# Scatter pacing code simplified, and the engine that fills the packed place table in PSUM changed

A Trainium2 kernel in Tile, reviewed for correctness before it was run.

## The reference

~~~python
import numpy as np
import jax
import jax.numpy as jnp
def _softmax(x, axis=-1):
    return jax.nn.softmax(x, axis=axis)
def _gelu(x):
    return jax.nn.gelu(x, approximate=True)
def _silu(x):
    return jax.nn.silu(x)
def _sigmoid(x):
    return jax.nn.sigmoid(x)
def _layernorm(x, axis=-1, eps=1e-05):
    m = jnp.mean(x, axis=axis, keepdims=True)
    v = jnp.var(x, axis=axis, keepdims=True)
    return (x - m) / jnp.sqrt(v + eps)
def _scatter_add(tgt, idx, src, axis=0):
    return tgt.at[idx].add(src)
def _segment_sum(src, seg, n):
    return jax.ops.segment_sum(src, seg, n)
kernel_name = 'mk_gnn_preln_d1_gnn_r8_e6f850'
def setup_inputs(seed: int=0):
    np.random.seed(seed)
    _w = jnp.asarray
    def _rec_inputs():
        import jax
        import jax.numpy as jnp
        _gk = jax.random.key(seed)
        x = -0.000202 + 1 * jax.random.normal(jax.random.fold_in(_gk, 1), (12500, 128), jnp.float32)
        _s = jax.random.randint(jax.random.fold_in(_gk, 2), (200000,), 0, 12500, jnp.int32)
        _d = jax.random.randint(jax.random.fold_in(_gk, 3), (200000,), 0, 12500, jnp.int32)
        _loop = jnp.arange(12500, dtype=jnp.int32)
        src = jnp.concatenate([_s, _d, _loop])
        dst = jnp.concatenate([_d, _s, _loop])
        _o = jnp.argsort(dst, stable=True)
        src = src[_o]
        dst = dst[_o]
        edge_attr_20 = -8.62073e-06 + 0.999901 * jax.random.normal(jax.random.fold_in(_gk, 12), (412500, 20), jnp.float32)
        edge_weight = jax.random.uniform(jax.random.fold_in(_gk, 13), (412500,), jnp.float32, 0.0, 0.999999)
        return (x, src, dst, edge_attr_20, edge_weight)
    x, src, dst, edge_attr_20, edge_weight = _rec_inputs()
    def _L0_gnn_setup():
        import jax, jax.numpy as jnp
        import numpy as np
        N_ATOMS = 6250
        N_EDGES = 200000
        N_ATOM_BASIS = 128
        N_RBF = 20
        N_FILTERS = 128
        LOG2 = 0.6931471805599453
        def ssp(x):
            return jax.nn.softplus(x) - LOG2
        key = jax.random.key(seed)
        ks = jax.random.split(key, 16)
        x = jax.random.normal(ks[0], (N_ATOMS, N_ATOM_BASIS), dtype=jnp.float32)
        f_ij = jax.random.normal(ks[1], (N_EDGES, N_RBF), dtype=jnp.float32)
        rcut_ij = jax.random.uniform(ks[2], (N_EDGES,), dtype=jnp.float32)
        idx_i = jnp.sort(jax.random.randint(ks[3], (N_EDGES,), 0, N_ATOMS))
        idx_j = jax.random.randint(ks[4], (N_EDGES,), 0, N_ATOMS)
        s = lambda fi: 1.0 / np.sqrt(fi)
        W_in2f = jax.random.normal(ks[5], (N_ATOM_BASIS, N_FILTERS), dtype=jnp.float32) * s(N_ATOM_BASIS)
        W_f1 = jax.random.normal(ks[6], (N_RBF, N_FILTERS), dtype=jnp.float32) * s(N_RBF)
        b_f1 = jnp.zeros((N_FILTERS,), dtype=jnp.float32)
        W_f2 = jax.random.normal(ks[7], (N_FILTERS, N_FILTERS), dtype=jnp.float32) * s(N_FILTERS)
        b_f2 = jnp.zeros((N_FILTERS,), dtype=jnp.float32)
        W_o1 = jax.random.normal(ks[8], (N_FILTERS, N_ATOM_BASIS), dtype=jnp.float32) * s(N_FILTERS)
        b_o1 = jnp.zeros((N_ATOM_BASIS,), dtype=jnp.float32)
        W_o2 = jax.random.normal(ks[9], (N_ATOM_BASIS, N_ATOM_BASIS), dtype=jnp.float32) * s(N_ATOM_BASIS)
        b_o2 = jnp.zeros((N_ATOM_BASIS,), dtype=jnp.float32)
        return {'x': x, 'f_ij': f_ij, 'rcut_ij': rcut_ij, 'idx_i': idx_i, 'idx_j': idx_j, 'W_in2f': W_in2f, 'W_f1': W_f1, 'b_f1': b_f1, 'W_f2': W_f2, 'b_f2': b_f2, 'W_o1': W_o1, 'b_o1': b_o1, 'W_o2': W_o2, 'b_o2': b_o2}
    _L0_gnn_all = _L0_gnn_setup()
    _L0_gnn_in = {k: v for k, v in _L0_gnn_all.items() if k in ('W_in2f', 'W_f1', 'b_f1', 'W_f2', 'b_f2', 'W_o1', 'b_o1', 'W_o2', 'b_o2')}
    del _L0_gnn_all
    return {'x': x, 'src': src, 'dst': dst, 'edge_attr_20': edge_attr_20, 'edge_weight': edge_weight, 'L0_gnn_W_in2f': _L0_gnn_in['W_in2f'], 'L0_gnn_W_f1': _L0_gnn_in['W_f1'], 'L0_gnn_b_f1': _L0_gnn_in['b_f1'], 'L0_gnn_W_f2': _L0_gnn_in['W_f2'], 'L0_gnn_b_f2': _L0_gnn_in['b_f2'], 'L0_gnn_W_o1': _L0_gnn_in['W_o1'], 'L0_gnn_b_o1': _L0_gnn_in['b_o1'], 'L0_gnn_W_o2': _L0_gnn_in['W_o2'], 'L0_gnn_b_o2': _L0_gnn_in['b_o2']}
def reference(x, src, dst, edge_attr_20, edge_weight, L0_gnn_W_in2f, L0_gnn_W_f1, L0_gnn_b_f1, L0_gnn_W_f2, L0_gnn_b_f2, L0_gnn_W_o1, L0_gnn_b_o1, L0_gnn_W_o2, L0_gnn_b_o2):
    import jax
    import jax.numpy as jnp
    def _L0_gnn_ref(x, f_ij, rcut_ij, idx_i, idx_j, W_in2f, W_f1, b_f1, W_f2, b_f2, W_o1, b_o1, W_o2, b_o2):
        import jax, jax.numpy as jnp
        import numpy as np
        N_ATOMS = 6250
        N_EDGES = 200000
        N_ATOM_BASIS = 128
        N_RBF = 20
        N_FILTERS = 128
        LOG2 = 0.6931471805599453
        def ssp(x):
            return jax.nn.softplus(x) - LOG2
        h = x @ W_in2f
        Wij = ssp(f_ij @ W_f1 + b_f1) @ W_f2 + b_f2
        Wij = Wij * rcut_ij[:, None]
        x_ij = h[idx_j] * Wij
        agg = jax.ops.segment_sum(x_ij, idx_i, num_segments=h.shape[0])
        out = ssp(agg @ W_o1 + b_o1) @ W_o2 + b_o2
        return out
    h = jnp.maximum(_layernorm(x, axis=-1), 0.0)
    x = x + _L0_gnn_ref(h, edge_attr_20, edge_weight, src, dst, L0_gnn_W_in2f, L0_gnn_W_f1, L0_gnn_b_f1, L0_gnn_W_f2, L0_gnn_b_f2, L0_gnn_W_o1, L0_gnn_b_o1, L0_gnn_W_o2, L0_gnn_b_o2)
    return x
~~~

## The kernel before

This version gave wrong values:

~~~text
output 0 (12500, 128): relative error 3.426e-02 (under 2e-2 is asked for); farthest at (5385, 99): 1.237647533416748 for 2.5846779346466064
~~~

Parts that the change does not touch are left out, as marked.

~~~python
from contextlib import ExitStack
import concourse.bass as bass
import concourse.tile as tile
from concourse import mybir
from concourse.ap import dram_disjoint_views
from concourse.masks import make_identity
from concourse._compat import with_exitstack
F32 = mybir.dt.float32
BF16 = mybir.dt.bfloat16
F16 = mybir.dt.float16
I32 = mybir.dt.int32
AF = mybir.ActivationFunctionType
ALU = mybir.AluOpType
PSUM = bass.MemoryType.PSUM
P = 128
TG = 16
CH = 512
NCHUNK = TG * P // CH
QT = CH // P
SEGS = (88, 44, 30, 14, 14, 8, 4)
XK = 300
RW = P + 1
VIEWS = 16
BG = 8
ZR = 8
ZN = 1
WR = 42
PK = 2
HOLD = 16
BACK = 16
SINGLE = 8
UT = 6
BIG = float(1 << 11)
EPS = 1e-5
FIRST = 64
NEAR = 2 * P
# ... lines 37 to 59 left out
):
    nc = tc.nc
    N, D = x.shape
    NG = f_t.shape[0]
    RBF = w_f1.shape[0]
    NT = NG * TG
    assert D == P and src_t.shape == (P, NT)
    NTILE = ceil_div(N, P)
    SUMT = ceil_div(N + P, P)
    parts = next(n for n in range(3, SUMT + 1) if SUMT % n == 0)
    const = ctx.enter_context(tc.tile_pool(name="const", bufs=1))
    NBLK = NTILE
    NFLAG = 6 * len(SEGS) + 9
    QB = QT * NBLK
    assert sum(SEGS) == NG
    NCH = ceil_div(n_edges, CH)
    class Segment:
        def __init__(self, k):
# ... lines 78 to 93 left out
            self.cleared = self.c0 + (self.c1 - self.c0) // 2 if k == 0 else self.c0
        def tiles(self, b):
            return self.T + (self.b0 <= b < self.b1)
        def row(self, b):
            return (b * self.T + min(max(b - self.b0, 0), self.b1 - self.b0)) * P
    def sbuf(name, shape, dtype=F32):
        return const.tile(shape, dtype, name=name)
    def spread(t, n):
        return t[:, None, :].to_broadcast([t.shape[0], n, P])
    QN = QT * P
    NQ = ceil_div(N, QN)
    NC = NG * NCHUNK
    NPART = ceil_div(NC, P)
    WP = 3 * WR
# ... lines 108 to 142 left out
    ln = ctx.enter_context(tc.tile_pool(name="ln", bufs=2))
    state = ctx.enter_context(tc.tile_pool(name="state", bufs=1))
    early_room = state.tile([P, NTILE * P], F32, name="early_room", tag="agg")
# ... lines 146 to 152 left out
    NP = NC // PK
# ... lines 154 to 159 left out
    def load_x(q):
        n = min(QT, NTILE - q * QT)
        full = min(n, N // P - q * QT)
        xb = ln.tile([P, QT, P], F32, name="xb")
# ... lines 164 to 198 left out
    def relative(k):
        n = parts_c[k][1]
        d0 = ln.tile([P, 1], F32, name="d0")
# ... lines 202 to 206 left out
    def ranges(psum):
        ends = ln.tile([P, 2, NPART], F32, name="ends", bufs=1)
# ... lines 209 to 217 left out
        worst = ln.tile([P, 1], F32, name="worst_rel", bufs=1)
# ... lines 219 to 279 left out
    def make_h(q, psum):
# ... lines 281 to 286 left out
        st = ln.tile([P, QT, 6], F32, name="st")
        mv = ln.tile([P, QT, 2], F32, name="mv")
# ... lines 289 to 291 left out
        rs = ln.tile([P, QT], F32, name="rs")
# ... lines 293 to 295 left out
        ve = ln.tile([P, QT], F32, name="ve")
        nc.vector.tensor_scalar(ve[:, :n], mv[:, :n, 1], EPS, -0.5, op0=ALU.add, op1=ALU.mult)
        r2 = ln.tile([P, QT], F32, name="r2")
# ... lines 299 to 309 left out
        xT = ln.tile([P, QT, P], F32, name="xT")
# ... lines 311 to 315 left out
        hb = ln.tile([P, QT, 3, P], BF16, name="hb")
# ... lines 317 to 366 left out
    def finish(t0, n, sT, quad, psum, z, xo=None, v=None):
        pieces = x_pieces(t0, n)
        if xo is None:
            xo = quad.tile([P, QT, P], F32, name="xo", bufs=6)
# ... lines 371 to 374 left out
        a_n = quad.tile([P, CH], F32, name="a_out", tag="a", bufs=4)[:, :n * P]
        r_n = quad.tile([P, CH], F32, name="r_out", tag="r", bufs=4)[:, :n * P]
# ... lines 377 to 381 left out
        if v is None:
            v = psum.tile([P, QT, P], F32, name="v_out", tag="v", bufs=3)
# ... lines 384 to 392 left out
    def anyway(edge, quad, psum):
        none = edge.tile([P, SUMT // parts * P], F32, name="none", bufs=1)
# ... lines 395 to 398 left out
        with tc.For_i(0, NG, 1) as g:
            f = edge.tile([P, CH], F32, name="f")
# ... lines 401 to 404 left out
            for name, t in (("src", src_t), ("dst", dst_t)):
                e = edge.tile([P, TG], I32, name=name)
                nc.sync.dma_start(e, t[:, bass.ds(g * TG, TG)])
                ends.append(e)
            rcut = edge.tile([P, TG], F32, name="rcut")
            nc.sync.dma_start(rcut, rcut_t[:, bass.ds(g * TG, TG)])
            src = edge.tile([P, TG], F32, name="src_f")
            nc.vector.tensor_copy(src, ends[0])
            a = edge.tile([P, NCHUNK, CH], F32, name="a")
            r = edge.tile([P, NCHUNK, CH], F32, name="r")
            for c in range(NCHUNK):
                z = psum.tile([P, 2, CH], F32, name="z")[:, 0, :]
# ... lines 417 to 420 left out
            count = edge.tile([P, TG], F32, name="count")
            other = edge.tile([P, TG], F32, name="other")
            row = edge.tile([P, TG], I32, name="row")
            for t in range(TG):
                c, i = divmod(t, QT)
                nodes = psum.tile([P, P], F32, name="nodes")
                nc.tensor.transpose(nodes, src[:, t:t + 1].to_broadcast([P, P]), ident)
                same = quad.tile([P, P], F32, name="same")
                nc.vector.tensor_scalar(same, nodes, src[:, t:t + 1], rcut[:, t:t + 1],
                                        op0=ALU.is_equal, op1=ALU.mult)
                mark = quad.tile([P, P], F32, name="mark")
# ... lines 432 to 440 left out
                near = quad.tile([P, 3, P], BF16, name="near")
# ... lines 442 to 444 left out
                v = psum.tile([P, P], F32, name="v", bufs=3)
                nc.tensor.matmul(v, r[:, c, i * P:(i + 1) * P], wf2, start=True, stop=True)
                hg = quad.tile([P, P], F32, name="hg")
                nc.vector.tensor_add(hg, near[:, 1, :], near[:, 2, :])
                nc.vector.tensor_add(hg, hg, near[:, 0, :])
                m = quad.tile([P, P], F32, name="m")
                nc.vector.tensor_add(m, v, bf2)
                nc.vector.tensor_mul(m, m, hg)
                acc = psum.tile([P, P], F32, name="acc")
                nc.tensor.matmul(acc, same, m, start=True, stop=True)
                o = quad.tile([P, P], F32, name="o")
# ... lines 456 to 459 left out
        for t0 in range(0, NTILE, QT):
            n = min(QT, NTILE - t0)
            o = quad.tile([P, QT, P], F32, name="s_out")
            nc.sync.dma_start(o[:, :n, :], sums[t0 * P:(t0 + n) * P, :].rearrange("(c p) f -> p c f", p=P))
            tps = psum.tile([P, QT, P], F32, name="t_out", tag="nodes")
            for i in range(n):
                nc.tensor.transpose(tps[:, i, :], o[:, i, :], ident)
            sT = quad.tile([P, QT, P], F32, name="sT")
            nc.scalar.activation(sT[:, :n, :], tps[:, :n, :], AF.Copy)
            z = psum.tile([P, 2, CH], F32, name="z_out", tag="z")[:, 0, :]
            for _ in finish(t0, n, sT[:, :n, :].rearrange("p c f -> p (c f)"), quad, psum, z):
                pass
    with tc.tile_pool(name="edge", bufs=2) as edge, tc.tile_pool(
        name="quad", bufs=3
    ) as quad, tc.tile_pool(name="state_ps", bufs=1, space=PSUM) as state_ps:
        NB = 2
        SB = 8
        kept = {}
        counts = state_ps.tile([P, CH], F32, name="counts")
        free = counts[:, :QB]
        count_ps = counts[:, QB:QB + P // 2].bitcast(BF16)
        z_ps = [state_ps.tile([P, CH], F32, name=f"z{i}") for i in range(2)]
        free_v = free.rearrange("p (t b) -> p t b", b=NBLK)
        def bank(name):
            return state_ps.tile([P, QT, P], F32, name=name)
# ... lines 485 to 490 left out
        def clear(seg):
            todo = []
            def put(b, e, low):
# ... lines 494 to 496 left out
                for q in range(0, 2 * (e - b), P):
                    n = min(P, 2 * (e - b) - q)
                    for r in range(low, half - low, ZN * ZR):
                        w = min(ZN * ZR, half - low - r)
                        todo.append((
                            v[q:q + n, r * RW:(r + w) * RW].rearrange("r (k f) -> r k f", f=ZR * RW),
                            zero[:n, None, :].to_broadcast([n, w // ZR, ZR * RW])))
# ... lines 504 to 507 left out
            for b in range(full, NBLK):
                low = seg.low if b < NBLK - 1 else seg.low_last
                half = seg.tiles(b) * P // 2
                n = (half - 2 * low) // ZR
                for r in range(2):
                    r0 = seg.row(b) + r * half + low
                    todo.append((seg.views[VIEWS][r0:r0 + n * ZR, :]
                                 .rearrange("(q c) f -> q (c f)", c=ZR), zero[:n, :]))
            return todo
        puts = []
        def covered(inst, back=0):
            if len(sigs) > back:
                tc.add_manual_dep(inst.ins, sigs[-1 - back].ins.name,
                                  mybir.DependencyInfo(mybir.DependencyClass.Sync,
                                                       mybir.DependencyReason.DATA),
                                  reason="one signal of TensorE for all of a step")
            return inst
        sigs = []
        def behind(inst, k, i):
            if k - BACK >= 0:
                tc.add_manual_dep(inst.ins, puts[(k - BACK) * QT + i],
                                  mybir.DependencyInfo(mybir.DependencyClass.Sync,
                                                       mybir.DependencyReason.DATA),
                                  reason="pace of the scatters")
        class Columns:
            def __init__(self, seg, i):
                self.seg = seg
                g = seg.g0 + i * SB
                self.w = w = min(SB, ceil_div(seg.c1, NCHUNK) - g) * TG
                cols = slice(g * TG, g * TG + w)
                self.src_i = edge.tile([P, SB * TG], I32, name="src_i", bufs=3)
                nc.sync.dma_start(self.src_i[:, :w], src_t[:, cols])
                self.rcut = edge.tile([P, SB * TG], F32, name="rcut", bufs=3)
                nc.sync.dma_start(self.rcut[:, :w], rcut_t[:, cols])
                self.work = self.pieces()
            def edges(self):
                w, src_i = self.w, self.src_i
                part = edge.tile([P, SB * TG], I32, name="part")
# ... lines 546 to 548 left out
                self.blk = edge.tile([P, SB * TG], F32, name="blk", bufs=3)
# ... lines 550 to 554 left out
                self.place = edge.tile([P, SB * TG], F32, name="place", bufs=3)
                nc.vector.tensor_copy(self.place[:, :w], src_i[:, :w])
                yield
            def starts(self):
                seg, w, blk = self.seg, self.w, self.blk
                row = edge.tile([P, 2, SB * TG], F32, name="row_of")
# ... lines 561 to 572 left out
                self.start = edge.tile([P, SB * TG], F32, name="start", bufs=3)
# ... lines 574 to 590 left out
        def columns_of(seg, i):
            key = segs.index(seg), i
            if key not in all_columns:
                all_columns[key] = Columns(seg, i)
            return all_columns[key]
        class Group:
            def __init__(self, g):
                self.g = g
                self.seg = next(s for s in segs if s.g0 * NCHUNK <= g * NCHUNK < s.c1)
                self.n = min(NCHUNK, NCH - g * NCHUNK)
                if g % NB == 0:
                    f = edge.tile([P, NB, CH], F32, name="f")
# ... lines 603 to 610 left out
                self.rel = edge.tile([WP, NCHUNK, CH], BF16, name="rel", bufs=4)
# ... lines 612 to 618 left out
            def rows(self, c):
# ... lines 620 to 625 left out
                at = k // PK - heads[i].start
                if not kept.get("starts"):
                    top = tables[t][1]
                    n = next((n for n in range(1, HOLD) if at + n == shifts[i].shape[1]
                              or tables[table_of[k + n * PK]][1] != top), HOLD)
                    _, starts = nc.values_load_multi_w_load_instructions(
                        shifts[i][0:1, at:at + n], engines=[mybir.EngineType.SP],
                        min_val=0, max_val=top - WR,
                        skip_runtime_bounds_check_because="clamped to its table's rows on chip")
                    kept["starts"] = list(starts)
                start = kept["starts"].pop(0)
                self.near[c] = edge.tile([WP, P], BF16, name="near", bufs=8)
                load = nc.sync.dma_start(self.near[c], h3_t[t][bass.ds(start, WR), :]
# ... lines 639 to 646 left out
            def hidden_log(self, c, n=2):
                for k in range(c, c + n):
                    self.a[k] = quad.tile([P, CH], F32, name="a", bufs=4)
                    nc.scalar.activation(self.a[k], z_ps[k % 2], AF.Abs, bias=bf1)
                    softplus_logs(self.a[k])
            def hidden_end(self, c, n=2):
                for k in range(c, c + n):
                    self.r[k] = quad.tile([P, CH], F32, name="r", bufs=4)
                    nc.vector.scalar_tensor_tensor(self.r[k], z_ps[k % 2], nbf1, self.a.pop(k),
                                                   op0=ALU.max, op1=ALU.add)
            def blocks(self, c):
                inb = quad.tile([P, QT, NBLK], F16, name="inb")
# ... lines 659 to 663 left out
            def rank(self, c):
                seg = self.seg
                if c == 0:
                    self.top = edge.tile([P, TG], F32, name="top")
                    self.slot = edge.tile([P, TG], I32, name="slot", bufs=8)
                k = self.g * NCHUNK + c
                if k > seg.c0:
                    self.pass_on()
                kept["mm"] = nc.tensor.matmul(free, after, self.inb[c], start=k == seg.c0,
                                              stop=False, skip_group_check=True)
                kept["inb"] = self.inb[c]
            def rank_end(self, c):
# ... lines 676 to 678 left out
                k = self.g * NCHUNK + c
                if k == seg.c1 - 1:
                    later.append(self.limits(self.used(c)))
                elif k == seg.cleared - 1 and seg.cleared > seg.c0:
                    later.append(self.cleared_limits(self.used(c)))
                if c == self.n - 1 or self.g == 0:
                    w = slice(c * QT if self.g == 0 else 0, (c + 1) * QT)
                    top = self.top[:, w]
                    nc.vector.scalar_tensor_tensor(top, top, -BIG,
# ... lines 688 to 695 left out
            def used(self, c):
                used = state.tile([1, QT, NBLK], F32, name="used")
# ... lines 698 to 701 left out
            def cleared_limits(self, used):
                seg = self.seg
                self.limit(6 * len(segs), ALU.is_gt, seg.low, used[:, :, :NBLK - 1])
                yield
                self.limit(6 * len(segs) + 1, ALU.is_gt, seg.low_last, used[:, :, NBLK - 1:])
            def limits(self, used):
                seg = self.seg
                i = 6 * segs.index(seg)
                self.limit(i, ALU.is_lt, seg.low, used[:, :, :NBLK - 1])
                yield
# ... lines 712 to 716 left out
                for b0, b1 in ((0, seg.b0), (seg.b0, seg.b1), (seg.b1, NBLK)):
                    i += 1
                    if b0 < b1:
                        self.limit(i + 1, ALU.is_gt, seg.tiles(b0) * P // 2,
                                   both[:, :, 0, b0:b1])
                        yield
            def limit(self, k, op, bound, used):
                ext = state.tile([1, 1], F32, name="ext")
                nc.vector.tensor_reduce(ext, used, axis=mybir.AxisListType.XY,
                                        op=ALU.max if op == ALU.is_gt else ALU.min)
                nc.vector.tensor_scalar(bad[:, k:k + 1], ext, float(bound), None, op0=op)
            def window(self, c):
                at = quad.tile([WP, CH], BF16, name="at")
# ... lines 730 to 732 left out
            def bias(self, c):
                v = v_bank()
                nc.scalar.activation(v, spread(bf12, QT), AF.Copy)
                return v
            def value(self, c, v):
                r = self.r.pop(c)
                k = self.g * NCHUNK + c - 1
                for i in range(QT):
# ... lines 741 to 746 left out
            def pick(self, c, at, ps):
                near = self.near.pop(c)
                k = self.g * NCHUNK + c - 2
                for i in range(QT):
                    mm = nc.tensor.matmul(ps[:, i, :], at[:, i * P:(i + 1) * P], near,
                                          start=i == 0, stop=i == QT - 1, skip_group_check=True)
                    if i == 1:
                        behind(mm, k, 1 - k % 2)
                    if i == 2:
                        behind(mm, k, 3 - k % 2)
                kept["mm"] = mm
            def picked(self, c, ps):
                hg = quad.tile([P, QT, P], F32, name="hg")
                for i in range(QT):
                    j = c * QT + i
                    act = nc.scalar.activation(hg[:, i, :], ps[:, i, :], AF.Copy,
                                               scale=self.col(self.cols.rcut)[:, j:j + 1])
                    if i == 0:
                        covered(act)
                return hg
            def message(self, c, v, hg):
                o = quad.tile([P, QT, RW], F32, name="o", bufs=BACK)
                nc.vector.tensor_copy(o[:, :, P], self.col(self.cols.place)[:, c * QT:(c + 1) * QT])
                covered(nc.vector.tensor_mul(o[:, :, :P], v, hg))
                self.o[c] = o
            def scatter(self, c, tiles, after=None):
                views = self.seg.views
                o = self.o[c] if tiles[-1] < QT - 1 else self.o.pop(c)
                for i in tiles:
                    j = c * QT + i
                    put = nc.gpsimd.indirect_dma_start(
                        out=views[j % VIEWS],
                        out_offset=bass.IndirectOffsetOnAxis(ap=self.slot[:, j:j + 1], axis=0),
                        in_=o[:, i, :],
                        in_offset=None,
                    )
                    puts.append(put.ins.name)
                    if i == tiles[0] and after is not None:
                        tc.add_manual_dep(
                            put.ins, after.ins.name,
                            mybir.DependencyInfo(mybir.DependencyClass.Sync,
                                                 mybir.DependencyReason.DATA),
                            reason="pace of TensorE")
                    if i == 0 and self.g * NCHUNK + c == self.seg.cleared:
                        for name in self.seg.clears:
                            tc.add_manual_dep(
                                put.ins, name,
                                mybir.DependencyInfo(mybir.DependencyClass.Sync,
                                                     mybir.DependencyReason.DATA),
                                reason="cleared slots")
        class Collect:
            def __init__(self, seg):
                self.seg = seg
                self.units = []
                b = 0
                while b < NBLK:
                    T = seg.tiles(b)
                    n = next(n for n in (4, 2, 1) if n == 1 or n * T <= UT and b % n == 0
                             and b + n <= NBLK and seg.tiles(b + n - 1) == T)
                    k = ceil_div(T, UT)
                    cuts = [T * i // k for i in range(k + 1)]
# ... lines 808 to 810 left out
            def load(self, u):
                if u >= len(self.units):
                    return
                b, nb, t0, nt = self.units[u]
                T, r = self.seg.tiles(b), self.seg.row(b)
                m = edge.tile([P, UT, RW], F32, name="m", bufs=7)
                load = nc.sync.dma_start(
# ... lines 818 to 823 left out
            def compare(self, u, engine=nc.vector):
                _, nb, _, nt = self.units[u]
                n = nb * nt
                to = edge.tile([P, UT, P], F32, name="to", bufs=5)
                m = self.m[u]
                if engine is nc.vector:
                    nc.vector.tensor_tensor(to[:, :n, :],
                                            count_ps[:, None, :].to_broadcast([P, n, P]),
                                            m[:, :n, P:].to_broadcast([P, n, P]),
                                            op=ALU.is_equal)
                else:
                    for j in range(n):
                        engine.tensor_scalar(to[:, j, :], places, m[:, j, P:], None,
                                             op0=ALU.is_equal)
                self.to[u] = to
            def add(self, u, j0=0, j1=None):
                b0, nb, t0, nt = self.units[u]
                if j1 is None:
                    j1 = nb * nt
                m, to = self.m[u], self.to[u]
                if j1 == nb * nt:
                    del self.m[u], self.to[u]
                for j in range(j0, j1):
                    b, t = b0 + j // nt, t0 + j % nt
                    i = b % QT
                    if i == 0 and t == 0:
                        self.acc[b // QT] = self.room(b // QT)
                    kept["mm"] = nc.tensor.matmul(
                        self.acc[b // QT][:, i, :], m[:, j, :P], to[:, j, :],
                        start=t == 0, stop=t == self.seg.tiles(b) - 1)
                    if t == self.seg.tiles(b) - 1 and (i == QT - 1 or b == NBLK - 1):
                        self.done.append(b)
                        owed.append(self)
            def room(self, q):
                kept["turn"] = kept.get("turn", -1) + 1
                if "rest" in kept and kept["turn"] % 3 == 2:
                    return v_ps[0]
                return banks[kept["turn"] % (3 if "rest" in kept else 2)]
            def ends(self, u):
                b0, nb, t0, nt = self.units[u]
                b = b0 + nb - 1
                return t0 + nt == self.seg.tiles(b) and (b % QT == QT - 1 or b == NBLK - 1)
            def keep(self):
                for b in self.done:
                    b0 = b // QT * QT
                    acc = self.acc.pop(b // QT)
                    if "agg" not in kept:
                        kept["agg"] = state.tile([P, NBLK, P], F32, name="agg")
                    sums_b = kept["agg"][:, b0:b + 1, :]
                    if self.seg is segs[0]:
                        nc.scalar.activation(sums_b, acc[:, :b + 1 - b0, :], AF.Copy)
                    else:
                        nc.vector.tensor_add(sums_b, sums_b, acc[:, :b + 1 - b0, :])
                self.done = []
        groups = {}
        NEXT = table_of.index(1) - 1
        LC, PIECES = 20, 2
        LG, LW, LR, LZ, LL, EZ = 12, 6, 6, 4, 3, 2
        DELAY, BEYOND = BACK + 1, 20
        HEAD = (0, 2, 4)
        def of(k):
            return groups[k // NCHUNK], k % NCHUNK
        hgs, ats, vs, bs = {}, {}, {}, {}
        owed = []
        made = {}
        def part(name, upto, make):
            for j in range(made.get(name, -1) + 1, min(upto, NCH - 1) + 1):
                make(*of(j))
                made[name] = j
        def pairs(make):
# ... lines 894 to 905 left out
            g.blocks(c)
        def hidden(g, c, n=2):
            g.hidden(c, n)
        def hidden_log(g, c, n=2):
            g.hidden_log(c, n)
        def hidden_end(g, c, n=2):
            g.hidden_end(c, n)
        def window(g, c):
            g.window(c)
            ats[g.g * NCHUNK + c] = g.at_w
        def group(j):
            if j not in groups and j < NG:
                groups[j] = Group(j)
        def ranks(j):
            if 0 <= j < NCH:
                g, c = of(j)
                g.rank(c)
                yield
                g.rank_end(c)
        tops, ps = [], {}
        waiting = []
        LAG, PACED, BURST, PB = 1, 24, 1, 0
        LONE = segs[0].c1 + DELAY
        def step(k, units=()):
            def has(j):
                return 0 <= j < NCH
            if k >= LC - NCHUNK and k % NCHUNK == 0 and k + LC < NCH:
                g = (k + LC) // NCHUNK
                seg = next(s for s in segs if g < s.g0 + SEGS[segs.index(s)])
                if (g - seg.g0) % SB == 0:
                    later.append(columns_of(seg, (g - seg.g0) // SB).work)
            for j in range(max(groups) + 1, min(k + LG, 2 * k + 8) // NCHUNK + 1):
                group(j)
            part("rows", min(k + LW, 2 * k + 5, NEXT if k < NEXT - 3 else NCH), rows)
            for c, u in units:
                c.load(u + AHEAD)
            def message(k):
                g, c = of(k)
                g.message(c, vs.pop(k), hgs.pop(k))
                waiting.append((k, 0))
                scatter(k)
            def scatter(k, point=None):
                while waiting:
                    j, i = waiting[0]
                    after = None
                    if PACED <= j and k < NCH - PACED // 2:
                        if j > k - LAG or len([w for w in waiting if w[0] <= k - LAG]) < BURST:
                            return
                        if PB >= 0:
                            after = sigs[-1 - PB]
                        n = BURST
                    else:
                        n = 1
                    while n > 0 and waiting:
                        j, i = waiting.pop(0)
                        g, c = of(j)
                        g.scatter(c, range(QT), after)
                        after = None
                        n -= 1
            def keep():
                for c in owed:
                    c.keep()
                owed.clear()
            if k not in HEAD:
                part("end", min(k + EZ, made.get("log", -1)), pairs(hidden_end))
            if k in vs:
                message(k)
            for r in tops:
                for _ in r:
                    pass
            tops.clear()
            part("blocks", min(k + LR + 1, 2 * k + 3), blocks)
            for c, u in units:
                c.compare(u)
            keep()
            if has(k + 1):
                g, c = of(k + 1)
                hgs[k + 1] = g.picked(c, ps.pop(k + 1))
            if has(k + 1) and k + 1 not in vs:
                vs[k + 1] = of(k + 1)[0].value(of(k + 1)[1], bs.pop(k + 1))
            if k in HEAD:
                part("log", k + LZ - 1, pairs(hidden_log))
            for c, u, j0, j1 in jobs.get(k, ()):
                c.add(u, j0, j1)
            if has(k + 2):
                g, c = of(k + 2)
                if k + 2 not in ps:
                    ps[k + 2] = v_bank()
                g.pick(c, ats.pop(k + 2), ps[k + 2])
                if k + 2 > 0:
                    bs[k + 2] = g.bias(c)
                if k in (1, 3):
                    part("hidden", k + LZ, pairs(hidden))
                    vs[k + 2] = g.value(c, bs.pop(k + 2))
            part("window", k + 3, window)
            for _ in range(PIECES):
                while later and next(later[0], "end") == "end":
                    later.pop(0)
            if 0 <= k <= HEAD[-1]:
                message(k + 1)
            if k not in HEAD[:-1]:
                part("hidden", k + LZ, pairs(hidden))
            upto = max(made["rank"], min(k + LR, 2 * k + 3))
# ... lines 1009 to 1013 left out
            for r in ready[-1:]:
                next(r, None)
                tops.append(r)
            if k in HEAD:
                part("end", made["log"] - 1, pairs(hidden_end))
            if k not in HEAD and k != -1:
                part("log", min(k + LL, made["hidden"]), pairs(hidden_log))
            if k >= 0:
                sigs.append(kept["mm"])
        zeros = {}
        units = {}
        jobs = {}
        collects = [Collect(seg) for seg in segs]
        AHEAD = 3
        clears = [(seg, d) for seg in segs for d in clear(seg)]
        due = [seg.cleared - 20 if seg is segs[0] else seg.c0 - 10 for seg in segs]
        todo = [sum(seg is s for s, _ in clears) for seg in segs]
        t0, i = 8, 0
        while i < len(segs):
            j = max(range(i, len(segs)), key=lambda j: sum(todo[i:j + 1]) / (due[j] - t0))
            n = sum(todo[i:j + 1])
            for m in range(n):
                zeros.setdefault(t0 + m * (due[j] - t0) // n, []).append(clears.pop(0))
            t0, i = due[j], j + 1
        at = [min(seg.c1 + DELAY, NCH) for seg in segs[:-1]]
        work = [sum(seg.tiles(b) for b in range(NBLK)) for seg in segs[:-1]]
        end = NCH + BEYOND
        rate = {}
        while len(rate) < len(at):
            n = len(at) - len(rate)
            j = max(range(n), key=lambda j: sum(work[j:n]) / (end - at[j]))
            for i in range(j, n):
# ... lines 1046 to 1049 left out
        for i, c in enumerate(collects[:-1]):
            for u, (_, nb, _, nt) in enumerate(c.units):
                n = nb * nt
                for j in range(n):
                    pos = max(pos, at[i])
                    k = max(k, int(pos) + 1)
                    work_k = jobs.setdefault(k, [])
                    if work_k and work_k[-1][:2] == (c, u):
                        work_k[-1] = c, u, work_k[-1][2], j + 1
                    else:
                        work_k.append((c, u, j, j + 1))
                    if j == 0:
                        units.setdefault(k - 1, []).append((c, u))
                    pos += 1 / rate[i]
                if c.ends(u):
# ... lines 1065 to 1068 left out
        def x_ahead(homes, engine, b):
            pending = []
            for q, xo in homes:
# ... lines 1072 to 1074 left out
                xs[q] = xo
                pending.append((xo, pieces))
                yield
                yield
                if len(pending) > 2:
                    x_bias(*pending.pop(0), engine, b)
            for w in pending:
                yield
# ... lines 1083 to 1086 left out
        NX, NOW = 8, 5
        def early_homes():
            for q in range(NX):
                if q < 6:
                    yield q, ln.tile([P, QT, P], F32, name="xo", tag=("xb", "xT", "left")[q // 2],
                                     bufs=2)
                else:
                    t = ln.tile([P, QT, 3, P], BF16, name="xo", tag="hb", bufs=2)
                    yield q, as_quad(t.rearrange("p c k f -> p (c k f)")[:, :2 * CH].bitcast(F32))
        def late_homes():
            for q in range(NX, NX + 12, 2):
                if q < NX + 8:
                    t = edge.tile([P, NCHUNK, CH], BF16, name="xr", tag="rel", bufs=4)
                    t = t.rearrange("p c e -> p (c e)").bitcast(F32)
                else:
                    t = edge.tile([P, NB, CH], F32, name="xf", tag="f")
# ... lines 1103 to 1105 left out
            for q in range(NX + 12, NX + 14):
                yield q, quad.tile([P, QT, P], F32, name="xh", tag="hg")
            for q in range(NX + 14, NQ):
                t = quad.tile([P, QT, RW], F32, name="xm", tag="o", bufs=BACK)
                yield q, t[:, :, :P]
        def rest():
# ... lines 1112 to 1121 left out
                yield
                rel_store(k)
                for _ in range(4):
                    yield
            yield from ranges(banks[0])
            late_biases(banks[0])
            nc.scalar.activation(bo2_ps, bo2, AF.Copy)
        def side():
            others = rest()
            for i in range(1000):
                if i % 9 == 0 and 2 + i // 9 < NQ:
                    quads.append(make_h(2 + i // 9, banks[0]))
                for m in list(quads):
                    if next(m, 1):
                        quads.remove(m)
                if i >= 5 and next(others, 1) and not quads and 2 + i // 9 >= NQ:
                    return
                yield
        with tc.manual_schedule():
            constants()
            nc.vector.tensor_copy(pairs16, places)
            nc.scalar.activation(counts[:, QB:QB + P // 2], pairs16.bitcast(F32), AF.Copy)
            h = [make_h(q, banks[0]) for q in range(2)]
            next(h[0])
            next(h[0])
            relative(0)
            shift(0)
            group(0)
            early[1] = load_x(1)
            next(h[0])
            for _ in groups[0].cols.edges():
                pass
            next(h[0])
            part("hidden", 0, hidden)
            groups[0].blocks(0)
            made["blocks"] = 0
            next(h[0])
            groups[0].hidden_log(0, 1)
            next(h[0])
            part("rows", 3, rows)
            biases(banks[0])
            bs[0] = groups[0].bias(0)
            groups[0].hidden_log(1, 1)
# ... lines 1165 to 1171 left out
            part("window", 0, window)
            vs[0] = groups[0].value(0, bs.pop(0))
            next(ready, None)
            made["rank"] = 0
# ... lines 1176 to 1179 left out
            x_early = x_ahead(early_homes(), nc.vector, bo2_ps)
            for k in range(-3, max(NCH, max(units) + 1)):
                for seg, d in zeros.get(k, ()):
                    seg.clears.append(nc.sync.dma_start(*d).ins.name)
                now = units.get(k, ())
                for c, u in now:
                    if u == 0:
                        for i in range(AHEAD):
                            c.load(i)
                if k == NCH:
                    kept["rest"] = True
                step(k, now)
                if k >= 0:
                    for m in h[:1] if k <= HEAD[-1] + 1 else h:
                        next(m, None)
                if k > NEXT - 3:
# ... lines 1196 to 1201 left out
            worst = state.tile([1, 1], F32, name="worst")
# ... lines 1203 to 1207 left out
            for q, xo in late_homes():
                xs[q] = xo
                late.append((xo, x_pieces(q * QT, min(QT, NTILE - q * QT))))
            for w in late[:NOW]:
                x_load(*w)
# ... lines 1213 to 1216 left out
            for q in range(NQ):
                n = min(QT, NTILE - q * QT)
                sT = kept["agg"][:, q * QT:q * QT + n, :].rearrange("p c f -> p (c f)")
                outs.append(finish(q * QT, n, sT, quad, None, z_ps[q % 2], xs[q], v_ps[1 + q % 2]))
            def stages(q):
                for d in (1, 2, 3, 4, 5):
                    if 0 <= q - d < NQ:
                        next(outs[q - d], None)
            def x_next(u):
                for w in x_due.pop(u - 3, ()):
                    x_bias(*w, nc.gpsimd, bo2)
                if u % 3 < 2 and NOW < len(late):
                    w = late.pop(NOW)
                    x_load(*w)
                    x_due[u] = [w]
# ... lines 1232 to 1238 left out
            q = 0
            for u in range(len(last.units)):
                last.load(u + 5)
                x_next(u)
                if u + 2 < len(last.units):
                    last.compare(u + 2, nc.gpsimd if u > 6 and u % 2 else nc.vector)
                done = last.done
                last.done = []
# ... lines 1247 to 1258 left out
    with tc.If(missed > 0):
        with tc.tile_pool(name="any_e", bufs=2) as edge, tc.tile_pool(
            name="any_q", bufs=2
        ) as quad, tc.tile_pool(name="any_ps", bufs=1, space=PSUM) as psum:
            anyway(edge, quad, psum)
_WEIGHTS = ["W_in2f", "W_f1", "b_f1", "W_f2", "b_f2", "W_o1", "b_o1", "W_o2", "b_o2"]
def kernel(**inputs):
# ... lines 1266 to 1292 left out
    args = [
        nc.dram_tensor(f"in_{k}", a.shape, mybir.dt.from_np(a.dtype), kind="ExternalInput").ap()
        for k, a in arrays.items()
    ]
    args.append(nc.dram_tensor("out_0", x.shape, F32, kind="ExternalOutput").ap())
# ... lines 1298 to 1302 left out
~~~

## The change

The change removes the tuning switches around the message scatters (`BURST`, `PB`, `LONE`, partial `tiles`). Each chunk now goes out whole; from chunk 24 (`PACED`) until the tail, it goes out one step behind its message and is paced by the latest TensorE signal. The packed bf16 table of places that shares the `counts` bank is now copied into PSUM by VectorE instead of ScalarE. That copy moves two bf16 values per 4-byte word, so the bits have to arrive untouched for the equality test in `Collect.compare`.

~~~diff
--- before.py
+++ after.py
@@ -768,21 +768,21 @@
                 o = quad.tile([P, QT, RW], F32, name="o", bufs=BACK)
                 nc.vector.tensor_copy(o[:, :, P], self.col(self.cols.place)[:, c * QT:(c + 1) * QT])
                 covered(nc.vector.tensor_mul(o[:, :, :P], v, hg))
                 self.o[c] = o
-            def scatter(self, c, tiles, after=None):
+            def scatter(self, c, after=None):
                 views = self.seg.views
-                o = self.o[c] if tiles[-1] < QT - 1 else self.o.pop(c)
-                for i in tiles:
+                o = self.o.pop(c)
+                for i in range(QT):
                     j = c * QT + i
                     put = nc.gpsimd.indirect_dma_start(
                         out=views[j % VIEWS],
                         out_offset=bass.IndirectOffsetOnAxis(ap=self.slot[:, j:j + 1], axis=0),
                         in_=o[:, i, :],
                         in_offset=None,
                     )
                     puts.append(put.ins.name)
-                    if i == tiles[0] and after is not None:
+                    if i == 0 and after is not None:
                         tc.add_manual_dep(
                             put.ins, after.ins.name,
                             mybir.DependencyInfo(mybir.DependencyClass.Sync,
                                                  mybir.DependencyReason.DATA),
@@ -923,10 +923,9 @@
                 yield
                 g.rank_end(c)
         tops, ps = [], {}
         waiting = []
-        LAG, PACED, BURST, PB = 1, 24, 1, 0
-        LONE = segs[0].c1 + DELAY
+        LAG, PACED = 1, 24
         def step(k, units=()):
             def has(j):
                 return 0 <= j < NCH
             if k >= LC - NCHUNK and k % NCHUNK == 0 and k + LC < NCH:
@@ -941,28 +940,18 @@
                 c.load(u + AHEAD)
             def message(k):
                 g, c = of(k)
                 g.message(c, vs.pop(k), hgs.pop(k))
-                waiting.append((k, 0))
+                waiting.append(k)
                 scatter(k)
-            def scatter(k, point=None):
+            def scatter(k):
                 while waiting:
-                    j, i = waiting[0]
-                    after = None
-                    if PACED <= j and k < NCH - PACED // 2:
-                        if j > k - LAG or len([w for w in waiting if w[0] <= k - LAG]) < BURST:
-                            return
-                        if PB >= 0:
-                            after = sigs[-1 - PB]
-                        n = BURST
-                    else:
-                        n = 1
-                    while n > 0 and waiting:
-                        j, i = waiting.pop(0)
-                        g, c = of(j)
-                        g.scatter(c, range(QT), after)
-                        after = None
-                        n -= 1
+                    j = waiting[0]
+                    paced = PACED <= j and k < NCH - PACED // 2
+                    if paced and j > k - LAG:
+                        return
+                    g, c = of(waiting.pop(0))
+                    g.scatter(c, sigs[-1] if paced else None)
             def keep():
                 for c in owed:
                     c.keep()
                 owed.clear()
@@ -1139,9 +1128,9 @@
                 yield
         with tc.manual_schedule():
             constants()
             nc.vector.tensor_copy(pairs16, places)
-            nc.scalar.activation(counts[:, QB:QB + P // 2], pairs16.bitcast(F32), AF.Copy)
+            nc.vector.tensor_copy(counts[:, QB:QB + P // 2], pairs16.bitcast(F32))
             h = [make_h(q, banks[0]) for q in range(2)]
             next(h[0])
             next(h[0])
             relative(0)
~~~

## The check

The check is the build for the chip, then a run in the instruction-level simulator with its race detector on. The run must end, and the outputs must be finite and agree with the reference within bounds. The ways it can end:

A. it passes
B. a data race: two accesses to the same memory (SBUF, PSUM or DRAM) that nothing orders, a PSUM bank conflict among them
C. a semaphore race: a wait that different increments can meet, or an increment or clear that is not ordered with a wait and can change what the wait sees
D. deadlock or hang: instructions wait on each other for ever, whether the build finds the cycle, the simulator stops, or the run times out
E. NaN or inf turns up in an output or on the way
F. wrong values: finite, but they differ from the reference by more than the check allows
G. a read of memory that was never written or still holds another tile's data, or an access out of bounds
H. the build refuses the kernel: no space, an operand or instruction that the hardware rules do not allow, or a check of the builder such as low-precision accumulation
I. the chip stops the program with an error

## The review, before the run

The earlier version built, ran and passed the race detector, but its values were 3.4e-2 off. The question is whether either edit can alter a value or an ordering.

**Scatter path.** With `LAG, PACED, BURST, PB = 1, 24, 1, 0`, the old loop returned when `j > k - LAG`. Its second test, fewer than one waiting entry, could never hold after that. It then took `sigs[-1]`, popped one chunk and called `g.scatter(c, range(QT), after)`.
- The new loop has the same test, pops one chunk, and passes `sigs[-1] if paced else None`.
- `tiles[-1] < QT - 1` was 3 < 3, so the old code always popped `self.o`, as the new code does.
- `tiles[0]` was 0, so the dependency still sits on the first put.
- The order of `puts` is unchanged, so `puts[(k - BACK) * QT + i]` names the same instructions.
- The tail still drains: from `k >= NCH - PACED // 2` no chunk is paced, and each `message(k)` empties `waiting`.
- The clears are still waited for at chunk `seg.cleared`.

This half is equivalent instruction for instruction.

**The `counts` bank.** `QB` is 4 × 98 = 392, and the table fills columns 392 to 455 of 512.
- The rank matmul writes only `free`, columns 0 to 391. Its `start=k == seg.c0` clears written bits, not data (Trainium skill, "PSUM — Partial Sum Buffer"), so the table survives each segment.
- The write is fp32, a 4-byte dtype at an aligned address, so VectorE may make it.
- The input `pairs16` is written by VectorE one line earlier. Tile orders that same-engine read, the later TensorE writes to the bank, and the later VectorE reads.
- The copy comes before any use of `count_ps`, so nothing is read unwritten.

No new race, deadlock or refusal appears.

**Does the copy change values?** The words hold bf16 places. Word 4 is places 8 and 9, or 0x41104100. High halves run from 0x3F80 to 0x42FE, so no word is a denormal, NaN or infinity. A ScalarE `Copy` with scale 1 and no bias should return the same fp32 word, and VectorE should too. If so, the table is identical in both versions.

**Does the reported error fit a damaged table?**
- A lossy fp32 copy would hurt low halves, the even places. Low halves start with 0x4 or are zero, so rounding cannot carry into the odd places.
- The farthest element is row 5385 = 42 × 128 + 9, an odd place stored in a high half.
- A damaged column would drop whole sums for all 98 nodes at that place. The GNN term has an rms near 0.8, so one lost place gives about 0.05 relative error and single differences near 3. Losing every even place would give far more.
- The report shows 0.034 and a largest difference of 1.35. That looks like a few hundred to about 1,500 edges of 412,500 lost or weighted wrongly, on the order of one to three chunks of 512.

That pattern points to the message path: the first chunks in `HEAD`, a bias seeded by ScalarE in `bias` and then accumulated on, the table windows in `rows`, or the bank turns in `room`. The diff touches none of them. With a fixed instruction order and no race, their values should repeat.

**Least trusted place.** It is the premise that the ScalarE copy was already exact. If the simulator's `Copy` disturbs the low bits of a word, the VectorE copy is a real repair. The odd row and the size of the error argue against that.

**Numerics otherwise.** The three-part bf16 tables and fp32 sums are unchanged, and nothing new can make NaN.

Chances: A 0.33, B 0.03, C 0.01, D 0.02, E 0.01, F 0.56, G 0.02, H 0.02, I 0.00.
Forecast: F

## The result

The version gave wrong values.

~~~text
output 0 (12500, 128): relative error 3.426e-02 (under 2e-2 is asked for); farthest at (5385, 99): 1.237647533416748 for 2.5846779346466064
~~~

## The repair

A later version passed the same check. Against the failing version:

~~~diff
--- before.py
+++ after.py
@@ -479,21 +479,19 @@
         free = counts[:, :QB]
         count_ps = counts[:, QB:QB + P // 2].bitcast(BF16)
         z_ps = [state_ps.tile([P, CH], F32, name=f"z{i}") for i in range(2)]
         free_v = free.rearrange("p (t b) -> p t b", b=NBLK)
         def bank(name):
             return state_ps.tile([P, QT, P], F32, name=name)
         banks = [bank(f"sums{i}") for i in range(2)]
         v_ps = [bank(f"v{i}") for i in range(3)]
         bo2_ps = banks[1][:, 0, :]
-        def v_bank():
-            kept["v"] = (kept.get("v", -1) + 1) % 3
-            return v_ps[kept["v"]]
+        v_free = list(v_ps)
         def clear(seg):
             todo = []
             def put(b, e, low):
                 half = seg.tiles(b) * P // 2
                 v = seg.views[VIEWS][seg.row(b):seg.row(e), :].rearrange(
                     "(r c) f -> r (c f)", c=half)
                 for q in range(0, 2 * (e - b), P):
                     n = min(P, 2 * (e - b) - q)
                     for r in range(low, half - low, ZN * ZR):
@@ -725,19 +723,19 @@
                 nc.vector.tensor_reduce(ext, used, axis=mybir.AxisListType.XY,
                                         op=ALU.max if op == ALU.is_gt else ALU.min)
                 nc.vector.tensor_scalar(bad[:, k:k + 1], ext, float(bound), None, op0=op)
             def window(self, c):
                 at = quad.tile([WP, CH], BF16, name="at")
                 nc.vector.tensor_scalar(at, self.rel[:, c, :], prow[:WP, :], None,
                                         op0=ALU.is_equal)
                 self.at_w = at
             def bias(self, c):
-                v = v_bank()
+                v = v_free.pop(0)
                 nc.scalar.activation(v, spread(bf12, QT), AF.Copy)
                 return v
             def value(self, c, v):
                 r = self.r.pop(c)
                 k = self.g * NCHUNK + c - 1
                 for i in range(QT):
                     mm = nc.tensor.matmul(v[:, i, :], r[:, i * P:(i + 1) * P], wf2,
                                           start=False, stop=True, skip_group_check=True)
                     if i in (1, 2):
@@ -934,19 +932,20 @@
                 if (g - seg.g0) % SB == 0:
                     later.append(columns_of(seg, (g - seg.g0) // SB).work)
             for j in range(max(groups) + 1, min(k + LG, 2 * k + 8) // NCHUNK + 1):
                 group(j)
             part("rows", min(k + LW, 2 * k + 5, NEXT if k < NEXT - 3 else NCH), rows)
             for c, u in units:
                 c.load(u + AHEAD)
             def message(k):
                 g, c = of(k)
-                g.message(c, vs.pop(k), hgs.pop(k))
+                g.message(c, vs[k], hgs.pop(k))
+                v_free.append(vs.pop(k))
                 waiting.append(k)
                 scatter(k)
             def scatter(k):
                 while waiting:
                     j = waiting[0]
                     paced = PACED <= j and k < NCH - PACED // 2
                     if paced and j > k - LAG:
                         return
                     g, c = of(waiting.pop(0))
@@ -963,54 +962,55 @@
                 for _ in r:
                     pass
             tops.clear()
             part("blocks", min(k + LR + 1, 2 * k + 3), blocks)
             for c, u in units:
                 c.compare(u)
             keep()
             if has(k + 1):
                 g, c = of(k + 1)
-                hgs[k + 1] = g.picked(c, ps.pop(k + 1))
+                hgs[k + 1] = g.picked(c, ps[k + 1])
+                v_free.append(ps.pop(k + 1))
             if has(k + 1) and k + 1 not in vs:
                 vs[k + 1] = of(k + 1)[0].value(of(k + 1)[1], bs.pop(k + 1))
             if k in HEAD:
                 part("log", k + LZ - 1, pairs(hidden_log))
             for c, u, j0, j1 in jobs.get(k, ()):
                 c.add(u, j0, j1)
             if has(k + 2):
                 g, c = of(k + 2)
                 if k + 2 not in ps:
-                    ps[k + 2] = v_bank()
+                    ps[k + 2] = v_free.pop(0)
                 g.pick(c, ats.pop(k + 2), ps[k + 2])
                 if k + 2 > 0:
                     bs[k + 2] = g.bias(c)
                 if k in (1, 3):
                     part("hidden", k + LZ, pairs(hidden))
                     vs[k + 2] = g.value(c, bs.pop(k + 2))
             part("window", k + 3, window)
             for _ in range(PIECES):
                 while later and next(later[0], "end") == "end":
                     later.pop(0)
             if 0 <= k <= HEAD[-1]:
                 message(k + 1)
+            if k in HEAD:
+                part("end", made["log"] - 1, pairs(hidden_end))
             if k not in HEAD[:-1]:
                 part("hidden", k + LZ, pairs(hidden))
             upto = max(made["rank"], min(k + LR, 2 * k + 3))
             ready = [ranks(j) for j in range(made["rank"] + 1, upto + 1)]
             made["rank"] = upto
             for r in ready[:-1]:
                 for _ in r:
                     pass
             for r in ready[-1:]:
                 next(r, None)
                 tops.append(r)
-            if k in HEAD:
-                part("end", made["log"] - 1, pairs(hidden_end))
             if k not in HEAD and k != -1:
                 part("log", min(k + LL, made["hidden"]), pairs(hidden_log))
             if k >= 0:
                 sigs.append(kept["mm"])
         zeros = {}
         units = {}
         jobs = {}
         collects = [Collect(seg) for seg in segs]
         AHEAD = 3
~~~

## Which parts matter

Each of these was run through the same check:

- only the part of the repair at lines 995 to 1007 (from `if k not in HEAD[:-1]:`) of the failing version: passed the check

## Why

The fault lies in the order of two statements in `step`. It predates this change and acts only at k = 4.

Two PSUM tiles, `z_ps[0]` and `z_ps[1]`, hold the hidden pre-activations. `hidden` fills them (its body is left out). `hidden_log` reads `z_ps[k % 2]` first. `hidden_end` reads it again: `nc.vector.scalar_tensor_tensor(self.r[k], z_ps[k % 2], nbf1, self.a.pop(k), op0=ALU.max, op1=ALU.add)`. A bank may take chunk j + 2 only after chunk j's `hidden_end`. `NCHUNK` is 4, so the index inside a group has the parity of the chunk.

Outside `HEAD = (0, 2, 4)` the order is right. "end" runs at the top up to `k + EZ` = k + 2, and "hidden" later fills up to `k + LZ` = k + 4, in the same bank. In `HEAD` steps "end" moves to the bottom, up to `made["log"] - 1`. That is harmless at 0 and 2, because `if k not in HEAD[:-1]:` skips "hidden" there. `HEAD[:-1]` is (0, 2), so step 4 has both.

Counting the trips:
- k = 2: "log" reaches 5, and "end" reaches 4 at the bottom.
- k = 3: "end" reaches 5 at the top, "hidden" reaches 7 in the `k in (1, 3)` branch, and "log" reaches 6.
- k = 4: "log" reaches 7. Then `part("hidden", k + LZ, pairs(hidden))` makes chunk 8 in `z_ps[0]`. Only afterwards does `part("end", made["log"] - 1, pairs(hidden_end))` run chunk 6, from `z_ps[0]`.

Chunk 6 therefore adds its own log term to the maximum taken from chunk 8's pre-activation. Its filter weights are wrong, and so are its 512 messages. They are finite. `pairs` is left out; if it makes 8 and 9 together at that point, chunk 7 is spoilt too.

The size fits. A rough estimate, assuming normal pre-activations and about 500 output rows with one bad edge each, gives a relative error near 0.03 for one chunk and 0.04 for two. The tool reported 3.426e-02.

No other check speaks up. Every access is ordered in the order the code gives, so there is no race. `z_ps` holds long-lived tiles rewritten in place, so no tile changes hands.

The repair that matters moves the `if k in HEAD:` "end" statement above `if k not in HEAD[:-1]:`. Chunk 6 is then read before chunk 8 is written, and Tile keeps that write behind the read. This is a cure: the values become right. The run with only lines 995 to 1007 of the repair passed. At k = 0 and 2 the move only puts "end" before the ranks, and no printed line of `rank` or `rank_end` touches `z_ps`.

The rest of the repair replaces `v_bank()` by the list `v_free`. It is not needed for this check, since the part run kept the rotation and passed. The change under review, the scatter clean-up and the VectorE copy, has nothing to do with the fault: the message is the same to every printed digit before and after.

The evidence does not settle whether one or two chunks were spoilt, nor why the repair also replaced the bank rotation. Skipping "hidden" at step 4 as well, by testing `HEAD` in place of `HEAD[:-1]`, was not run.

## On a chip

The chip would give wrong values too, without any error. The instruction order itself puts the overwrite of `z_ps[0]` before the last read of chunk 6, and the semaphores would only enforce that order. This rests on the code.

## The review in hindsight

The forecast was right. Two steps decided it: the proof that the new scatter loop issues the same instructions as the old one with `BURST` = 1 and `PB` = 0, and the reading of the error as "on the order of one to three chunks of 512", which argued against a damaged table. The trace above puts the damage at one chunk, or two if `pairs` joins them, and the review's first suspect, "the first chunks in `HEAD`", was the right place.

The review stopped at a list of four suspects and closed none of them. The `z_ps` banks do not appear in it at all, although `hidden_log` and `hidden_end` show both reads of `z_ps[k % 2]`, and `step` shows every bound. Writing down the "hidden", "log" and "end" limits for k = 2, 3 and 4 shows chunk 8 made before chunk 6 ends. That count needs none of the omitted lines, apart from trusting that `hidden` writes the bank its readers use and that `pairs`, which is left out, neither puts chunk 8 off nor ends chunk 6 early.

The other suspects, the ScalarE-seeded bias, the table windows and the turns in `room`, needed no change for the check to pass.

## What to carry to other kernels

Where a software pipeline has special start-up steps, list for each of them which chunk every stage reaches, and check that a bank's last reader comes before its next writer in code order. Look hardest at the last special step, where one stage already follows the steady rule and another does not. Ordering tools do not object to such an overwrite, because the accesses are ordered, only in the wrong order. An error message that is identical to every digit after an edit strongly suggests, without proving it, that the edit did not touch the fault.
